# Pair-product matmuls of the last two chunks moved to high/low fp32r parts held in the selection buffers, with the dense feature moved to the last slot

A Trainium2 kernel in raw Bass, reviewed for correctness before it was run.

## The reference

~~~python
import numpy as np
import jax
import jax.numpy as jnp
def _softmax(x, axis=-1):
    return jax.nn.softmax(x, axis=axis)
def _gelu(x):
    return jax.nn.gelu(x, approximate=True)
def _silu(x):
    return jax.nn.silu(x)
def _sigmoid(x):
    return jax.nn.sigmoid(x)
def _layernorm(x, axis=-1, eps=1e-05):
    m = jnp.mean(x, axis=axis, keepdims=True)
    v = jnp.var(x, axis=axis, keepdims=True)
    return (x - m) / jnp.sqrt(v + eps)
def _scatter_add(tgt, idx, src, axis=0):
    return tgt.at[idx].add(src)
def _segment_sum(src, seg, n):
    return jax.ops.segment_sum(src, seg, n)
kernel_name = 'mk_dlrm_tower_d1_rec_r8_207e86'
def setup_inputs(seed: int=0):
    np.random.seed(seed)
    _w = jnp.asarray
    def _rec_inputs():
        import jax
        import jax.numpy as jnp
        _tk = jax.random.key(seed)
        ids = jnp.stack([jax.random.randint(jax.random.fold_in(_tk, 200 + f), (512,), 0, v, jnp.int32) for f, v in enumerate([12500, 125000, 12500, 12500, 1250, 1000, 1000, 1250, 1000, 1250, 1000, 1250, 12500, 12500, 1000, 1250, 1000, 1250, 1000, 1000, 1000, 1250, 1000, 12500, 1000, 1250])], axis=1)
        tbl_0 = 0.05 * jax.random.normal(jax.random.fold_in(_tk, 500 + 0), (12500, 128), jnp.float32)
        tbl_1 = 0.05 * jax.random.normal(jax.random.fold_in(_tk, 500 + 1), (125000, 128), jnp.float32)
        tbl_2 = 0.05 * jax.random.normal(jax.random.fold_in(_tk, 500 + 2), (12500, 128), jnp.float32)
        tbl_3 = 0.05 * jax.random.normal(jax.random.fold_in(_tk, 500 + 3), (12500, 128), jnp.float32)
        tbl_4 = 0.05 * jax.random.normal(jax.random.fold_in(_tk, 500 + 4), (1250, 128), jnp.float32)
        tbl_5 = 0.05 * jax.random.normal(jax.random.fold_in(_tk, 500 + 5), (1000, 128), jnp.float32)
        tbl_6 = 0.05 * jax.random.normal(jax.random.fold_in(_tk, 500 + 6), (1000, 128), jnp.float32)
        tbl_7 = 0.05 * jax.random.normal(jax.random.fold_in(_tk, 500 + 7), (1250, 128), jnp.float32)
        tbl_8 = 0.05 * jax.random.normal(jax.random.fold_in(_tk, 500 + 8), (1000, 128), jnp.float32)
        tbl_9 = 0.05 * jax.random.normal(jax.random.fold_in(_tk, 500 + 9), (1250, 128), jnp.float32)
        tbl_10 = 0.05 * jax.random.normal(jax.random.fold_in(_tk, 500 + 10), (1000, 128), jnp.float32)
        tbl_11 = 0.05 * jax.random.normal(jax.random.fold_in(_tk, 500 + 11), (1250, 128), jnp.float32)
        tbl_12 = 0.05 * jax.random.normal(jax.random.fold_in(_tk, 500 + 12), (12500, 128), jnp.float32)
        tbl_13 = 0.05 * jax.random.normal(jax.random.fold_in(_tk, 500 + 13), (12500, 128), jnp.float32)
        tbl_14 = 0.05 * jax.random.normal(jax.random.fold_in(_tk, 500 + 14), (1000, 128), jnp.float32)
        tbl_15 = 0.05 * jax.random.normal(jax.random.fold_in(_tk, 500 + 15), (1250, 128), jnp.float32)
        tbl_16 = 0.05 * jax.random.normal(jax.random.fold_in(_tk, 500 + 16), (1000, 128), jnp.float32)
        tbl_17 = 0.05 * jax.random.normal(jax.random.fold_in(_tk, 500 + 17), (1250, 128), jnp.float32)
        tbl_18 = 0.05 * jax.random.normal(jax.random.fold_in(_tk, 500 + 18), (1000, 128), jnp.float32)
        tbl_19 = 0.05 * jax.random.normal(jax.random.fold_in(_tk, 500 + 19), (1000, 128), jnp.float32)
        tbl_20 = 0.05 * jax.random.normal(jax.random.fold_in(_tk, 500 + 20), (1000, 128), jnp.float32)
        tbl_21 = 0.05 * jax.random.normal(jax.random.fold_in(_tk, 500 + 21), (1250, 128), jnp.float32)
        tbl_22 = 0.05 * jax.random.normal(jax.random.fold_in(_tk, 500 + 22), (1000, 128), jnp.float32)
        tbl_23 = 0.05 * jax.random.normal(jax.random.fold_in(_tk, 500 + 23), (12500, 128), jnp.float32)
        tbl_24 = 0.05 * jax.random.normal(jax.random.fold_in(_tk, 500 + 24), (1000, 128), jnp.float32)
        tbl_25 = 0.05 * jax.random.normal(jax.random.fold_in(_tk, 500 + 25), (1250, 128), jnp.float32)
        _rk = jax.random.fold_in(_tk, 7)
        r_dense_features = -0.000520686 + 1.00062 * jax.random.normal(jax.random.fold_in(_rk, 101), (512, 128), jnp.float32)
        W_top1 = 0.0405887 * jax.random.normal(jax.random.fold_in(_tk, 801), (607, 512), jnp.float32)
        W_top2 = 0.0441942 * jax.random.normal(jax.random.fold_in(_tk, 802), (512, 256), jnp.float32)
        W_top3 = 0.0625 * jax.random.normal(jax.random.fold_in(_tk, 803), (256, 1), jnp.float32)
        b_top1 = jnp.zeros((512,), jnp.float32)
        b_top2 = jnp.zeros((256,), jnp.float32)
        return (r_dense_features, ids, tbl_0, tbl_1, tbl_2, tbl_3, tbl_4, tbl_5, tbl_6, tbl_7, tbl_8, tbl_9, tbl_10, tbl_11, tbl_12, tbl_13, tbl_14, tbl_15, tbl_16, tbl_17, tbl_18, tbl_19, tbl_20, tbl_21, tbl_22, tbl_23, tbl_24, tbl_25, W_top1, b_top1, W_top2, b_top2, W_top3)
    r_dense_features, ids, tbl_0, tbl_1, tbl_2, tbl_3, tbl_4, tbl_5, tbl_6, tbl_7, tbl_8, tbl_9, tbl_10, tbl_11, tbl_12, tbl_13, tbl_14, tbl_15, tbl_16, tbl_17, tbl_18, tbl_19, tbl_20, tbl_21, tbl_22, tbl_23, tbl_24, tbl_25, W_top1, b_top1, W_top2, b_top2, W_top3 = _rec_inputs()
    def _L0_rec_setup():
        import jax, jax.numpy as jnp
        import numpy as np
        F = 26
        B, D = (2048, 128)
        _IU0, _IU1 = np.triu_indices(F + 1, k=1)
        _IU0 = jnp.asarray(_IU0)
        _IU1 = jnp.asarray(_IU1)
        key = jax.random.key(seed)
        k1, k2 = jax.random.split(key)
        dense_features = jax.random.normal(k1, (B, D), dtype=jnp.float32)
        sparse_features = jax.random.normal(k2, (B, F, D), dtype=jnp.float32)
        return {'dense_features': dense_features, 'sparse_features': sparse_features}
    _L0_rec_all = _L0_rec_setup()
    _L0_rec_in = {k: v for k, v in _L0_rec_all.items() if k in ()}
    del _L0_rec_all
    return {'r_dense_features': r_dense_features, 'ids': ids, 'tbl_0': tbl_0, 'tbl_1': tbl_1, 'tbl_2': tbl_2, 'tbl_3': tbl_3, 'tbl_4': tbl_4, 'tbl_5': tbl_5, 'tbl_6': tbl_6, 'tbl_7': tbl_7, 'tbl_8': tbl_8, 'tbl_9': tbl_9, 'tbl_10': tbl_10, 'tbl_11': tbl_11, 'tbl_12': tbl_12, 'tbl_13': tbl_13, 'tbl_14': tbl_14, 'tbl_15': tbl_15, 'tbl_16': tbl_16, 'tbl_17': tbl_17, 'tbl_18': tbl_18, 'tbl_19': tbl_19, 'tbl_20': tbl_20, 'tbl_21': tbl_21, 'tbl_22': tbl_22, 'tbl_23': tbl_23, 'tbl_24': tbl_24, 'tbl_25': tbl_25, 'W_top1': W_top1, 'b_top1': b_top1, 'W_top2': W_top2, 'b_top2': b_top2, 'W_top3': W_top3}
def reference(r_dense_features, ids, tbl_0, tbl_1, tbl_2, tbl_3, tbl_4, tbl_5, tbl_6, tbl_7, tbl_8, tbl_9, tbl_10, tbl_11, tbl_12, tbl_13, tbl_14, tbl_15, tbl_16, tbl_17, tbl_18, tbl_19, tbl_20, tbl_21, tbl_22, tbl_23, tbl_24, tbl_25, W_top1, b_top1, W_top2, b_top2, W_top3):
    import jax
    import jax.numpy as jnp
    def _L0_rec_ref(dense_features, sparse_features):
        import jax, jax.numpy as jnp
        import numpy as np
        F = 26
        B, D = (2048, 128)
        _IU0, _IU1 = np.triu_indices(F + 1, k=1)
        _IU0 = jnp.asarray(_IU0)
        _IU1 = jnp.asarray(_IU1)
        combined = jnp.concatenate([dense_features[:, None, :], sparse_features], axis=1)
        interactions = jnp.einsum('bfd,bgd->bfg', combined, combined)
        interactions_flat = interactions[:, _IU0, _IU1]
        return jnp.concatenate([dense_features, interactions_flat], axis=1)
    e = jnp.stack([tbl_0[ids[:, 0]], tbl_1[ids[:, 1]], tbl_2[ids[:, 2]], tbl_3[ids[:, 3]], tbl_4[ids[:, 4]], tbl_5[ids[:, 5]], tbl_6[ids[:, 6]], tbl_7[ids[:, 7]], tbl_8[ids[:, 8]], tbl_9[ids[:, 9]], tbl_10[ids[:, 10]], tbl_11[ids[:, 11]], tbl_12[ids[:, 12]], tbl_13[ids[:, 13]], tbl_14[ids[:, 14]], tbl_15[ids[:, 15]], tbl_16[ids[:, 16]], tbl_17[ids[:, 17]], tbl_18[ids[:, 18]], tbl_19[ids[:, 19]], tbl_20[ids[:, 20]], tbl_21[ids[:, 21]], tbl_22[ids[:, 22]], tbl_23[ids[:, 23]], tbl_24[ids[:, 24]], tbl_25[ids[:, 25]]], axis=1)
    z = _L0_rec_ref(r_dense_features, e)
    z = z.reshape(z.shape[0], -1)
    h = jnp.concatenate([z, r_dense_features], axis=1)
    h = jnp.maximum(h @ W_top1 + b_top1, 0.0)
    h = jnp.maximum(h @ W_top2 + b_top2, 0.0)
    y = h @ W_top3
    return y
_drawn_inputs = setup_inputs
def setup_inputs(seed=0):
    import zlib
    import numpy as np
    out = dict(_drawn_inputs(seed))
    spreads = {'b_top1': (0.0, 0.1), 'b_top2': (0.0, 0.1)}
    factors = {}
    for name, (base, spread) in spreads.items():
        noise = np.random.default_rng([zlib.crc32(name.encode()), seed]).standard_normal(out[name].shape)
        drawn = base * np.exp(spread * noise) if base else spread * noise
        out[name] = jnp.asarray(drawn.astype(out[name].dtype))
    for name, factor in factors.items():
        out[name] = (out[name] * factor).astype(out[name].dtype)
    return out
~~~

## The kernel before

This version passed the check below.

~~~python
import concourse.bass as bass
from concourse import mybir
from contextlib import ExitStack
SELECTED = [5, 6, 8, 10, 14, 16, 18, 19, 20]
ROWS_SELECTED = 1000
TABLES = 26
GATHERED = [f for f in range(TABLES) if f not in SELECTED]
FEATURES = TABLES + 1
SLOT_FEATURES = [0] + [1 + f for f in GATHERED + SELECTED]
SHIFTS = (FEATURES + 1) // 2
P = 128
STRIPS = 4
def pair_places():
    seen, places = set(), []
    for slot in range(FEATURES):
        for shift in range(1, SHIFTS + 1):
            a, b = divmod(slot * FEATURES + slot + shift, FEATURES)
            if a >= FEATURES or (min(a, b), max(a, b)) in seen:
                places.append(None)
                continue
            seen.add((min(a, b), max(a, b)))
            low, high = sorted((SLOT_FEATURES[a], SLOT_FEATURES[b]))
            places.append(low * FEATURES - low * (low + 1) // 2 + high - low - 1)
    assert len(seen) == FEATURES * (FEATURES - 1) // 2
    return places
def build_tower(nc, dense_t, ids_gather, ids_select, tables, table_rows, w1_dense, w1_pairs, b1_cols,
                w2_rows, b2_cols, w3_cols, out):
    fp32 = mybir.dt.float32
    fp32r = mybir.dt.float32r
    int32 = mybir.dt.int32
    ALU = mybir.AluOpType
    ACT = mybir.ActivationFunctionType
    D, B = dense_t.shape
    H1 = w1_dense.shape[2]
    H2 = w2_rows.shape[2]
    M1, M2 = H1 // P, H2 // P
    CHUNKS = B // P
    COLS = P // STRIPS
    FOUR = STRIPS * FEATURES
    BLOCKS = 3
    PER_BLOCK = FEATURES // BLOCKS
    PAIR_P = PER_BLOCK * SHIFTS
    SQUARE = FEATURES + 1
    NG, NS = len(GATHERED), len(SELECTED)
    KS = table_rows.shape[2]
    STARTS = list(range(0, NG, 4))
    SIZES = [min(4, NG - s) for s in STARTS]
    GROUPS = len(SIZES)
    FILLS, FILL_COLS = 4, 8
    HALF_COLS = FILL_COLS // 2
    turns = [(c, g) for c in range(CHUNKS) for g in range(GROUPS)]
    index_of = {cg: n for n, cg in enumerate(turns)}
    FIRST_GRAM = max(NS - 1, GROUPS)
    FIRST_PART = 2
    WARM_UP = 12
    RAW = 3
    ctx = ExitStack()
    with ctx:
        def sb(name, shape, dt=fp32):
            return ctx.enter_context(nc.sbuf_tensor(name, shape, dt))
        def pb(name, shape):
            return ctx.enter_context(nc.psum_tensor(name, shape, fp32))
        def sem(name):
            return ctx.enter_context(nc.semaphore(name))
        ids = sb("ids", [P, CHUNKS * NG], int32)
        ids_rep = sb("ids_rep", [P, RAW, B], int32)
        row_int = sb("row_int", [P, KS], int32)
        row_id = sb("row_id", [P, KS])
        minus_row_id = sb("minus_row_id", [P, KS])
        select = [sb(f"select{i}", [P, KS, B], fp32r) for i in range(2)]
        table = sb("table", [P, RAW, KS, D])
        table_hi = [sb(f"table_hi{i}", [P, KS, D], fp32r) for i in range(2)]
        table_lo = [sb(f"table_lo{i}", [P, KS, D], fp32r) for i in range(2)]
        rows = sb("rows", [P, 2, NG, D])
        feats = sb("feats", [D, B, FEATURES])
        dense = sb("dense", [D, B])
        products = sb("products", [FOUR, 2, FOUR, COLS])
        zeros = sb("zeros", [P, B], mybir.dt.bfloat16)
        distance = sb("distance", [P, B])
        pair_rows = sb("pair_rows", [PAIR_P, BLOCKS, P])
        ident = sb("ident", [P, P])
        w1d = sb("w1d", [D, 2, H1])
        w1d_sum = sb("w1d_sum", [D, H1])
        w1p = sb("w1p", [PAIR_P, BLOCKS, H1])
        w2 = sb("w2", [P, M1, H2])
        w3 = sb("w3", [P, M2])
        b1 = sb("b1", [P, M1])
        b2 = sb("b2", [P, M2])
        h1 = sb("h1", [P, M1, P])
        h2 = sb("h2", [P, M2, P])
        y = sb("y", [1, B])
        scratch = nc.dram_tensor("pairs_scratch", (SQUARE, FEATURES, P), fp32, kind="Internal").ap()
        turned = [pb(f"turned{i}", [D, 4, P]) for i in range(2)]
        gram = [pb(f"gram{i}", [P, FILL_COLS, P]) for i in range(2)]
        mlp = [pb(f"mlp{i}", [P, 4, P]) for i in range(2)]
        mlp_of = [mlp if c < CHUNKS - 1 else turned for c in range(CHUNKS)]
        looked_up = [gram[i // 2][:, 4 * (i % 2):4 * (i % 2) + 4, :].rearrange("p k n -> p (k n)")
                     for i in range(4)]
        ids_in = sem("ids_in")
        dense_in = sem("dense_in")
        ids_rep_in = [sem(f"ids_rep_in{i}") for i in range(RAW)]
        table_in = [sem(f"table_in{i}") for i in range(RAW)]
        w1d_in = sem("w1d_in")
        w1p_in = sem("w1p_in")
        w2_in = sem("w2_in")
        small_in = sem("small_in")
        ident_done = sem("ident_done")
        row_int_done = sem("row_int_done")
        row_id_done = sem("row_id_done")
        zeros_done = sem("zeros_done")
        zeros_out = sem("zeros_out")
        w1_summed = sem("w1_summed")
        gathered = [[sem(f"gathered{half}_{n}") for n in range(NG)] for half in range(2)]
        hi_done = sem("hi_done")
        lo_done = sem("lo_done")
        select_done = sem("select_done")
        distance_done = sem("distance_done")
        select_act = sem("select_act")
        table_used = sem("table_used")
        table_placed = sem("table_placed")
        group_turned = sem("group_turned")
        placed_act = sem("placed_act")
        placed_dve = sem("placed_dve")
        dense_placed = sem("dense_placed")
        fill_done = sem("fill_done")
        kept_act = sem("kept_act")
        kept_dve = sem("kept_dve")
        pairs_out = sem("pairs_out")
        pairs_in = [sem(f"pairs_in{j}") for j in range(BLOCKS)]
        last_strip_out = sem("last_strip_out")
        last_block_in = sem("last_block_in")
        layer1_done = sem("layer1_done")
        h1_act = sem("h1_act")
        h1_dve = sem("h1_dve")
        layer2_done = sem("layer2_done")
        h2_act = sem("h2_act")
        h2_dve = sem("h2_dve")
        layer3_done = sem("layer3_done")
        y_done = sem("y_done")
        out_stored = sem("out_stored")
        block = ctx.enter_context(nc.Block())
        def store_strip(engine, c, strip):
            own = slice(FEATURES * strip, FEATURES * (strip + 1))
            return engine.dma_start(scratch[0:FEATURES, :, strip * COLS:(strip + 1) * COLS],
                                    products[own, c % 2, own, :])
        def load_block(engine, j):
            source = bass.AP(scratch.tensor, (PER_BLOCK * j * (FEATURES + 1) + 1) * P,
                             [[(FEATURES + 1) * P, PER_BLOCK], [P, SHIFTS], [1, P]])
            return engine.dma_start(pair_rows[:, j, :], source)
        def keep_half(engine_copy, c, n, half):
            at = n * FILL_COLS + half * HALF_COLS
            return engine_copy(products[:, c % 2, :, at:at + HALF_COLS].rearrange("p q t -> p t q"),
                               gram[n % 2][0:FOUR, half * HALF_COLS:(half + 1) * HALF_COLS, 0:FOUR])
        def group_to_feats(engine_copy, n):
            c, g = turns[n]
            lo, size = STARTS[g] + 1, SIZES[g]
            return engine_copy(feats[:, c * P:(c + 1) * P, lo:lo + size].rearrange("d b f -> d f b"),
                               turned[n % 2][:, 0:size, :])
        def on_vector(n):
            return n >= FIRST_GRAM and n % 2 == 1
        def wait_placed(engine, n):
            engine.wait_ge(placed_act, sum(not on_vector(i) for i in range(n + 1)))
            if any(on_vector(i) for i in range(n + 1)):
                engine.wait_ge(placed_dve, sum(on_vector(i) for i in range(n + 1)))
        @block.sync
        def _(sp):
            sp.dma_start(ids[:, :], ids_gather).then_inc(ids_in, 16)
            for i in range(NS):
                everywhere = ids_select[i:i + 1, :].broadcast_to([P, B])
                if i >= RAW:
                    sp.wait_ge(lo_done, i - RAW + 1)
                    sp.wait_ge(select_done, (KS - 1) * (i - RAW + 1))
                    sp.wait_ge(select_act, i - RAW + 1)
                sp.dma_start(ids_rep[:, i % RAW, :], everywhere).then_inc(ids_rep_in[i % RAW], 16)
                sp.dma_start(table[:, i % RAW, :, :], table_rows[i]).then_inc(table_in[i % RAW], 16)
                if i == RAW:
                    sp.dma_start(dense[:, :], dense_t).then_inc(dense_in, 16)
            sp.dma_start(w1p[:, :, :], w1_pairs).then_inc(w1p_in, 16)
            sp.dma_start(w1d[:, :, :], w1_dense).then_inc(w1d_in, 16)
            sp.dma_start(w2[:, :, :], w2_rows).then_inc(w2_in, 16)
            sp.dma_start(b1[:, :], b1_cols).then_inc(small_in, 16)
            sp.dma_start(b2[:, :], b2_cols).then_inc(small_in, 16)
            sp.dma_start(w3[:, :], w3_cols).then_inc(small_in, 16)
            sp.wait_ge(zeros_done, 1)
            sp.dma_start(scratch[FEATURES, 0:SHIFTS, :],
                         zeros[0:SHIFTS, 0:2 * P].bitcast(fp32)).then_inc(zeros_out, 16)
            sp.wait_ge(zeros_out, 16)
            for c in range(CHUNKS):
                last = c == CHUNKS - 1
                if c >= 1:
                    for j in range(BLOCKS):
                        sp.wait_ge(pairs_in[j], 16 * c)
                sp.wait_ge(kept_act, FILLS * (c + 1))
                sp.wait_ge(kept_dve, FILLS * (c + 1))
                for strip in range(STRIPS - last):
                    store_strip(sp, c, strip).then_inc(pairs_out, 16)
                if c >= 1:
                    sp.wait_ge(layer1_done, 2 * c)
                sp.wait_ge(pairs_out, 16 * (STRIPS * (c + 1) - last))
                if last:
                    sp.wait_ge(last_strip_out, 16)
                for j in range(BLOCKS - last):
                    load_block(sp, j).then_inc(pairs_in[j], 16)
            sp.wait_ge(y_done, CHUNKS)
            sp.dma_start(out, y[:, :]).then_inc(out_stored, 16)
            sp.wait_ge(out_stored, 16)
        @block.gpsimd
        def _(pool):
            pool.iota(row_int[:, :], [[1, KS]], base=0, channel_multiplier=KS).then_inc(row_int_done, 1)
            pool.memset(ident[:, :], 0.0).then_inc(ident_done, 1)
            pool.wait_ge(ident_done, 1)
            pool.affine_select(out=ident[:, :], in_=ident[:, :], compare_op=ALU.not_equal, fill=1.0,
                               base=0, pattern=[[-1, P]], channel_multiplier=1).then_inc(ident_done, 1)
            pool.wait_ge(ids_in, 16)
            for c in range(CHUNKS):
                for n in range(NG):
                    if c >= 2 and n in STARTS:
                        pool.wait_ge(group_turned, index_of[c - 2, STARTS.index(n)] + 1)
                    col = c * NG + n
                    pool.indirect_dma_start(
                        rows[:, c % 2, n, :], None, tables[GATHERED[n]],
                        bass.IndirectOffsetOnAxis(ids[:, col:col + 1], 0)).then_inc(gathered[c % 2][n], 16)
            for j in range(BLOCKS):
                pool.wait_ge(pairs_in[j], 16 * (CHUNKS - 1))
            pool.wait_ge(kept_act, FILLS * CHUNKS)
            pool.wait_ge(kept_dve, FILLS * CHUNKS)
            store_strip(pool, CHUNKS - 1, STRIPS - 1).then_inc(last_strip_out, 16)
            pool.wait_ge(layer1_done, 2 * (CHUNKS - 1))
            pool.wait_ge(pairs_out, 16 * (STRIPS * CHUNKS - 1))
            pool.wait_ge(last_strip_out, 16)
            load_block(pool, BLOCKS - 1).then_inc(last_block_in, 16)
        @block.scalar
        def _(act):
            def split(i):
                act.wait_ge(table_in[i % RAW], 16 * (i // RAW + 1))
                if i >= 2:
                    act.wait_ge(table_used, i - 1)
                nc.scalar.copy(table_hi[i % 2][:, :, :], table[:, i % RAW, :, :]).then_inc(hi_done, 1)
            def select_last(i):
                act.wait_ge(ids_rep_in[i % RAW], 16 * (i // RAW + 1))
                if i >= 1:
                    act.wait_ge(select_act, i)
                nc.scalar.activation(distance[:, :], ids_rep[:, i % RAW, :], ACT.Abs,
                                     bias=minus_row_id[:, KS - 1:KS]).then_inc(distance_done, 1)
                act.wait_ge(distance_done, i + 1)
                nc.scalar.activation(select[i % 2][:, KS - 1, :], distance[:, :], ACT.Relu, bias=1.0,
                                     scale=-1.0).then_inc(select_act, 1)
            def place_dense():
                act.wait_ge(dense_in, 16)
                for c in range(CHUNKS):
                    now = slice(c * P, (c + 1) * P)
                    op = nc.scalar.copy(feats[:, now, 0].rearrange("d (t s) -> d t s", s=STRIPS),
                                        dense[:, now].rearrange("d (s t) -> d t s", s=STRIPS))
                op.then_inc(dense_placed, 1)
            def place_table(i):
                act.wait_ge(table_used, i + 1)
                nc.scalar.copy(feats[:, :, 1 + NG + i], looked_up[i % 4]).then_inc(table_placed, 1)
            def place_group(n):
                act.wait_ge(group_turned, n + 1)
                group_to_feats(nc.scalar.copy, n).then_inc(placed_act, 1)
            def keep(c):
                for n in range(FILLS):
                    act.wait_ge(fill_done, FILLS * c + n + 1)
                    if n == 0 and c >= 2:
                        act.wait_ge(pairs_out, 16 * STRIPS * (c - 1))
                    keep_half(nc.scalar.copy, c, n, 0).then_inc(kept_act, 1)
            def activate1(c):
                act.wait_ge(layer1_done, 2 * c + 1)
                for m in range(M1 // 2):
                    op = nc.scalar.activation(h1[:, m, :], mlp_of[c][0][:, m, :], ACT.Relu, bias=b1[:, m:m + 1])
                op.then_inc(h1_act, 1)
            def activate2(c):
                act.wait_ge(layer2_done, 2 * c + 1)
                nc.scalar.activation(h2[:, 0, :], mlp[0][:, 0, :], ACT.Relu, bias=b2[:, 0:1]).then_inc(h2_act, 1)
                act.wait_ge(layer3_done, c + 1)
                nc.scalar.copy(y[0:1, c * P:(c + 1) * P], mlp[0][0:1, 0, :]).then_inc(y_done, 1)
            split(0)
            act.wait_ge(row_id_done, 2)
            select_last(0)
            split(1)
            select_last(1)
            for i in range(max(NS, FIRST_GRAM + 1)):
                if i < NS:
                    place_table(i)
                if i + 2 < NS:
                    split(i + 2)
                if i >= 1:
                    place_group(i - 1)
                if i + 2 < NS:
                    select_last(i + 2)
                if i == 4:
                    place_dense()
            keep(0)
            act.wait_ge(small_in, 48)
            for c in range(1, CHUNKS):
                if c >= 2:
                    activate1(c - 2)
                for g in range(GROUPS):
                    n = index_of[c, g]
                    if n >= FIRST_GRAM and not on_vector(n):
                        place_group(n)
                if c >= 2:
                    activate2(c - 2)
                keep(c)
            for c in range(CHUNKS - 2, CHUNKS):
                activate1(c)
                activate2(c)
        @block.vector
        def _(dve):
            def make_select(i):
                dve.wait_ge(ids_rep_in[i % RAW], 16 * (i // RAW + 1))
                if i >= 2:
                    dve.wait_ge(table_used, i - 1)
                for k in range(KS - 1):
                    nc.vector.tensor_scalar(select[i % 2][:, k, :], ids_rep[:, i % RAW, :], row_id[:, k:k + 1],
                                            None, ALU.is_equal).then_inc(select_done, 1)
            def split(i):
                dve.wait_ge(hi_done, i + 1)
                nc.vector.tensor_tensor(table_lo[i % 2][:, :, :], table[:, i % RAW, :, :],
                                        table_hi[i % 2][:, :, :].bitcast(fp32), ALU.subtract).then_inc(lo_done, 1)
            def keep(c):
                for n in range(FILLS):
                    dve.wait_ge(fill_done, FILLS * c + n + 1)
                    if n == 0 and c >= 2:
                        dve.wait_ge(pairs_out, 16 * STRIPS * (c - 1))
                    keep_half(nc.vector.tensor_copy, c, n, 1).then_inc(kept_dve, 1)
            def place_group(n):
                dve.wait_ge(group_turned, n + 1)
                group_to_feats(nc.vector.tensor_copy, n).then_inc(placed_dve, 1)
            def rectify1(c):
                dve.wait_ge(layer1_done, 2 * c + 2)
                for m in range(M1 // 2, M1):
                    op = nc.vector.tensor_scalar(h1[:, m, :], mlp_of[c][1][:, m - M1 // 2, :], b1[:, m:m + 1], 0.0,
                                                 ALU.add, ALU.max)
                op.then_inc(h1_dve, 1)
            def rectify2(c):
                dve.wait_ge(layer2_done, 2 * c + 2)
                nc.vector.tensor_scalar(h2[:, 1, :], mlp[1][:, 0, :], b2[:, 1:2], 0.0,
                                        ALU.add, ALU.max).then_inc(h2_dve, 1)
            nc.vector.memset(zeros[:, :], 0.0).then_inc(zeros_done, 1)
            dve.wait_ge(row_int_done, 1)
            nc.vector.tensor_copy(row_id[:, :], row_int[:, :]).then_inc(row_id_done, 1)
            nc.vector.tensor_scalar(minus_row_id[:, :], row_int[:, :], -1.0, None, ALU.mult).then_inc(row_id_done, 1)
            dve.wait_ge(row_id_done, 1)
            for i in range(NS):
                make_select(i)
                split(i)
            dve.wait_ge(w1d_in, 16)
            nc.vector.tensor_tensor(w1d_sum[:, :], w1d[:, 0, :], w1d[:, 1, :], ALU.add).then_inc(w1_summed, 1)
            keep(0)
            dve.wait_ge(small_in, 48)
            for c in range(1, CHUNKS):
                if c >= 2:
                    rectify1(c - 2)
                for g in range(GROUPS):
                    if on_vector(index_of[c, g]):
                        place_group(index_of[c, g])
                    if c >= 2 and g == 1:
                        rectify2(c - 2)
                keep(c)
            for c in range(CHUNKS - 2, CHUNKS):
                rectify1(c)
                rectify2(c)
        @block.tensor
        def _(pe):
            def look_up(i):
                pe.wait_ge(hi_done, i + 1)
                if i >= 4:
                    pe.wait_ge(table_placed, i - 3)
                for k in range(KS):
                    if k < KS - 1:
                        pe.wait_ge(select_done, (KS - 1) * i + k + 1)
                    else:
                        pe.wait_ge(select_act, i + 1)
                    nc.tensor.matmul(looked_up[i % 4], table_hi[i % 2][:, k, :], select[i % 2][:, k, :],
                                     start=(k == 0), stop=False)
                pe.wait_ge(lo_done, i + 1)
                for k in range(KS):
                    op = nc.tensor.matmul(looked_up[i % 4], table_lo[i % 2][:, k, :], select[i % 2][:, k, :],
                                          start=False, stop=(k == KS - 1))
                op.then_inc(table_used, 1)
            def turn(n):
                c, g = turns[n]
                if n >= 2:
                    wait_placed(pe, n - 2)
                for i in range(SIZES[g]):
                    pe.wait_ge(gathered[c % 2][STARTS[g] + i], 16 * (c // 2 + 1))
                    op = nc.tensor.transpose(turned[n % 2][:, i, :], rows[:, c % 2, STARTS[g] + i, :], ident[:, :])
                op.then_inc(group_turned, 1)
            def grams(c):
                wait_placed(pe, GROUPS * (c + 1) - 1)
                if c == 0:
                    pe.wait_ge(table_placed, NS)
                    pe.wait_ge(dense_placed, 1)
                for n in range(FILLS):
                    if FILLS * c + n >= 2:
                        pe.wait_ge(kept_act, FILLS * c + n - 1)
                        pe.wait_ge(kept_dve, FILLS * c + n - 1)
                    for k in range(FILL_COLS):
                        at = c * P + (n * FILL_COLS + k) * STRIPS
                        four = feats[:, at:at + STRIPS, :].rearrange("d s f -> d (s f)")
                        op = nc.tensor.matmul(gram[n % 2][0:FOUR, k, 0:FOUR], four, four, start=True, stop=True)
                    op.then_inc(fill_done, 1)
            def layer1(c, blocks):
                for k in blocks:
                    if k == 0:
                        if c == 0:
                            pe.wait_ge(w1_summed, 1)
                            pe.wait_ge(w1p_in, 16)
                            pe.wait_ge(w2_in, 16)
                            pe.wait_ge(small_in, 48)
                        elif c < CHUNKS - 1:
                            pe.wait_ge(y_done, c)
                        weights, moving = w1d_sum[:, :], dense[:, c * P:(c + 1) * P]
                    else:
                        if k == BLOCKS and c == CHUNKS - 1:
                            pe.wait_ge(last_block_in, 16)
                        else:
                            pe.wait_ge(pairs_in[k - 1], 16 * (c + 1))
                        weights, moving = w1p[:, k - 1, :], pair_rows[:, k - 1, :]
                    for m in range(M1):
                        op = nc.tensor.matmul(mlp_of[c][m // 2][:, m % 2, :], weights[:, m * P:(m + 1) * P], moving,
                                              start=(k == 0 and m % 2 == 0), stop=(k == BLOCKS),
                                              skip_group_check=True)
                        if k == BLOCKS and m % 2:
                            op.then_inc(layer1_done, 1)
            def layer2(c):
                pe.wait_ge(h1_act, c + 1)
                if c == CHUNKS - 1:
                    pe.wait_ge(y_done, c)
                for m in range(M2):
                    for k in range(M1):
                        if m == 0 and k == M1 // 2:
                            pe.wait_ge(h1_dve, c + 1)
                        op = nc.tensor.matmul(mlp[m][:, 0, :], w2[:, k, m * P:(m + 1) * P], h1[:, k, :],
                                              start=(k == 0), stop=(k == M1 - 1))
                    op.then_inc(layer2_done, 1)
            def layer3(c):
                for k in range(M2):
                    pe.wait_ge(h2_act if k == 0 else h2_dve, c + 1)
                    op = nc.tensor.matmul(mlp[0][0:1, 0, :], w3[:, k:k + 1], h2[:, k, :],
                                          start=(k == 0), stop=(k == M2 - 1))
                op.then_inc(layer3_done, 1)
            pe.wait_ge(zeros_done, 1)
            for _ in range(WARM_UP):
                nc.tensor.matmul(mlp[1][:, :, :].rearrange("p m n -> p (m n)"), zeros[:, 0:P], zeros[:, :],
                                 start=True, stop=True)
            pe.wait_ge(ident_done, 2)
            for i in range(max(NS, FIRST_GRAM + 1)):
                if i < NS:
                    look_up(i)
                if i >= 1:
                    turn(i - 1)
            grams(0)
            for c in range(1, CHUNKS):
                if c >= 2:
                    layer1(c - 2, range(BLOCKS + 1))
                for g in range(GROUPS):
                    if c >= 2 and g == FIRST_PART:
                        layer2(c - 2)
                    if index_of[c, g] >= FIRST_GRAM:
                        turn(index_of[c, g])
                if c >= 2:
                    layer3(c - 2)
                grams(c)
            layer1(CHUNKS - 2, range(BLOCKS + 1))
            layer1(CHUNKS - 1, [0])
            layer2(CHUNKS - 2)
            layer3(CHUNKS - 2)
            layer1(CHUNKS - 1, range(1, BLOCKS + 1))
            layer2(CHUNKS - 1)
            layer3(CHUNKS - 1)
def kernel(**inputs):
    import numpy as np
    import concourse.bacc as bacc
    from concourse import mybir
    from concourse.bass_utils import run_bass_kernel_spmd
    w1 = np.asarray(inputs["W_top1"])
    w2 = np.asarray(inputs["W_top2"])
    x = np.asarray(inputs["r_dense_features"])
    ids = np.asarray(inputs["ids"])
    batch, d = x.shape
    n_pairs = FEATURES * (FEATURES - 1) // 2
    h1, h2 = w2.shape
    w1_places = np.stack([np.zeros_like(w1[0]) if row is None else w1[d + row] for row in pair_places()])
    ids_cts = ids.reshape(batch // P, STRIPS, P // STRIPS, TABLES).transpose(0, 2, 1, 3)
    ks = -(-ROWS_SELECTED // P)
    table_rows = np.stack([
        np.concatenate([np.asarray(inputs[f"tbl_{f}"]), np.zeros((ks * P - ROWS_SELECTED, d), np.float32)])
        for f in SELECTED]).reshape(len(SELECTED), P, ks, d)
    arrays = {
        "dense_t": x.T,
        "ids_gather": ids_cts[..., GATHERED].reshape(batch // P, P, -1).transpose(1, 0, 2).reshape(P, -1),
        "ids_select": ids_cts[..., SELECTED].reshape(batch, -1).T,
        "table_rows": table_rows,
        "w1_dense": np.stack([w1[0:d], w1[d + n_pairs:]], axis=1),
        "w1_pairs": w1_places.reshape(3, -1, h1).transpose(1, 0, 2),
        "b1": np.asarray(inputs["b_top1"]).reshape(h1 // P, P).T,
        "w2": w2.reshape(h1 // P, P, h2).transpose(1, 0, 2),
        "b2": np.asarray(inputs["b_top2"]).reshape(h2 // P, P).T,
        "w3": np.asarray(inputs["W_top3"]).reshape(h2 // P, P).T,
    }
    for f in GATHERED:
        arrays[f"tbl_{f}"] = np.asarray(inputs[f"tbl_{f}"])
    arrays = {f"in_{name}": np.ascontiguousarray(a) for name, a in arrays.items()}
    nc = bacc.Bacc("TRN2", target_bir_lowering=False, num_devices=1)
    aps = {name[3:]: nc.dram_tensor(name, a.shape, mybir.dt.from_np(a.dtype), kind="ExternalInput").ap()
           for name, a in arrays.items()}
    out = nc.dram_tensor("out", (1, batch), mybir.dt.float32, kind="ExternalOutput").ap()
    build_tower(nc, aps["dense_t"], aps["ids_gather"], aps["ids_select"],
                {f: aps[f"tbl_{f}"] for f in GATHERED}, aps["table_rows"], aps["w1_dense"], aps["w1_pairs"],
                aps["b1"], aps["w2"], aps["b2"], aps["w3"], out)
    result = run_bass_kernel_spmd(nc, [arrays], core_ids=[0])
    return result.results[0]["out"].reshape(batch, 1)
~~~

## The change

For chunks 2 and 3 the Gram matmuls stop using plain fp32 and use fp32r operands instead. Each feature is split into a rounded high part and a remainder, and the product is formed as hi·hi + hi·lo + lo·hi in PSUM. The parts occupy the two `select` buffers, which are free once the table look-ups end. ScalarE writes the high parts, VectorE subtracts to get the low parts, and the dense feature moves to slot 26 so that the columns already on chip (looked-up tables and dense) form one run from `NG`.

~~~diff
--- before.py
+++ after.py
@@ -5,9 +5,9 @@
 ROWS_SELECTED = 1000
 TABLES = 26
 GATHERED = [f for f in range(TABLES) if f not in SELECTED]
 FEATURES = TABLES + 1
-SLOT_FEATURES = [0] + [1 + f for f in GATHERED + SELECTED]
+SLOT_FEATURES = [1 + f for f in GATHERED + SELECTED] + [0]
 SHIFTS = (FEATURES + 1) // 2
 P = 128
 STRIPS = 4
 def pair_places():
@@ -51,10 +51,12 @@
     turns = [(c, g) for c in range(CHUNKS) for g in range(GROUPS)]
     index_of = {cg: n for n, cg in enumerate(turns)}
     FIRST_GRAM = max(NS - 1, GROUPS)
     FIRST_PART = 2
+    SPLIT_FROM = 2
     WARM_UP = 12
     RAW = 3
+    assert P * FEATURES <= KS * B
     ctx = ExitStack()
     with ctx:
         def sb(name, shape, dt=fp32):
             return ctx.enter_context(nc.sbuf_tensor(name, shape, dt))
@@ -72,8 +74,10 @@
         table_hi = [sb(f"table_hi{i}", [P, KS, D], fp32r) for i in range(2)]
         table_lo = [sb(f"table_lo{i}", [P, KS, D], fp32r) for i in range(2)]
         rows = sb("rows", [P, 2, NG, D])
         feats = sb("feats", [D, B, FEATURES])
+        parts_hi, parts_lo = [select[i][:, :, :].rearrange("p k n -> p (k n)")[:, 0:P * FEATURES]
+                              .rearrange("p (b f) -> p b f", f=FEATURES) for i in range(2)]
         dense = sb("dense", [D, B])
         products = sb("products", [FOUR, 2, FOUR, COLS])
         zeros = sb("zeros", [P, B], mybir.dt.bfloat16)
         distance = sb("distance", [P, B])
@@ -120,8 +124,11 @@
         table_placed = sem("table_placed")
         group_turned = sem("group_turned")
         placed_act = sem("placed_act")
         placed_dve = sem("placed_dve")
+        own_high = sem("own_high")
+        own_low = sem("own_low")
+        low_placed = sem("low_placed")
         dense_placed = sem("dense_placed")
         fill_done = sem("fill_done")
         kept_act = sem("kept_act")
         kept_dve = sem("kept_dve")
@@ -152,14 +159,16 @@
             return engine_copy(products[:, c % 2, :, at:at + HALF_COLS].rearrange("p q t -> p t q"),
                                gram[n % 2][0:FOUR, half * HALF_COLS:(half + 1) * HALF_COLS, 0:FOUR])
         def group_to_feats(engine_copy, n):
             c, g = turns[n]
-            lo, size = STARTS[g] + 1, SIZES[g]
-            return engine_copy(feats[:, c * P:(c + 1) * P, lo:lo + size].rearrange("d b f -> d f b"),
-                               turned[n % 2][:, 0:size, :])
+            lo, size = STARTS[g], SIZES[g]
+            to = parts_hi if c >= SPLIT_FROM else feats[:, c * P:(c + 1) * P, :]
+            return engine_copy(to[:, :, lo:lo + size].rearrange("d b f -> d f b"), turned[n % 2][:, 0:size, :])
         def on_vector(n):
-            return n >= FIRST_GRAM and n % 2 == 1
+            return FIRST_GRAM <= n < GROUPS * SPLIT_FROM and n % 2 == 1
         def wait_placed(engine, n):
+            if n >= GROUPS * SPLIT_FROM:
+                engine.wait_ge(low_placed, n - GROUPS * SPLIT_FROM + 1)
             engine.wait_ge(placed_act, sum(not on_vector(i) for i in range(n + 1)))
             if any(on_vector(i) for i in range(n + 1)):
                 engine.wait_ge(placed_dve, sum(on_vector(i) for i in range(n + 1)))
         @block.sync
@@ -248,17 +257,23 @@
             def place_dense():
                 act.wait_ge(dense_in, 16)
                 for c in range(CHUNKS):
                     now = slice(c * P, (c + 1) * P)
-                    op = nc.scalar.copy(feats[:, now, 0].rearrange("d (t s) -> d t s", s=STRIPS),
+                    op = nc.scalar.copy(feats[:, now, FEATURES - 1].rearrange("d (t s) -> d t s", s=STRIPS),
                                         dense[:, now].rearrange("d (s t) -> d t s", s=STRIPS))
                 op.then_inc(dense_placed, 1)
             def place_table(i):
                 act.wait_ge(table_used, i + 1)
-                nc.scalar.copy(feats[:, :, 1 + NG + i], looked_up[i % 4]).then_inc(table_placed, 1)
+                nc.scalar.copy(feats[:, :, NG + i], looked_up[i % 4]).then_inc(table_placed, 1)
             def place_group(n):
                 act.wait_ge(group_turned, n + 1)
                 group_to_feats(nc.scalar.copy, n).then_inc(placed_act, 1)
+            def split_own(c):
+                if c == SPLIT_FROM:
+                    act.wait_ge(table_used, NS)
+                else:
+                    act.wait_ge(fill_done, FILLS * c)
+                nc.scalar.copy(parts_hi[:, :, NG:], feats[:, c * P:(c + 1) * P, NG:]).then_inc(own_high, 1)
             def keep(c):
                 for n in range(FILLS):
                     act.wait_ge(fill_done, FILLS * c + n + 1)
                     if n == 0 and c >= 2:
@@ -292,16 +307,20 @@
                     place_dense()
             keep(0)
             act.wait_ge(small_in, 48)
             for c in range(1, CHUNKS):
+                if c > SPLIT_FROM:
+                    split_own(c)
                 if c >= 2:
                     activate1(c - 2)
                 for g in range(GROUPS):
                     n = index_of[c, g]
                     if n >= FIRST_GRAM and not on_vector(n):
                         place_group(n)
                 if c >= 2:
                     activate2(c - 2)
+                if c == SPLIT_FROM - 1:
+                    split_own(c + 1)
                 keep(c)
             for c in range(CHUNKS - 2, CHUNKS):
                 activate1(c)
                 activate2(c)
@@ -317,8 +336,19 @@
             def split(i):
                 dve.wait_ge(hi_done, i + 1)
                 nc.vector.tensor_tensor(table_lo[i % 2][:, :, :], table[:, i % RAW, :, :],
                                         table_hi[i % 2][:, :, :].bitcast(fp32), ALU.subtract).then_inc(lo_done, 1)
+            def split_own(c):
+                dve.wait_ge(own_high, c - SPLIT_FROM + 1)
+                nc.vector.tensor_tensor(parts_lo[:, :, NG:], feats[:, c * P:(c + 1) * P, NG:],
+                                        parts_hi[:, :, NG:].bitcast(fp32), ALU.subtract).then_inc(own_low, 1)
+            def split_group(n):
+                dve.wait_ge(placed_act, sum(not on_vector(i) for i in range(n + 1)))
+                lo, size = STARTS[turns[n][1]], SIZES[turns[n][1]]
+                group_lo, group_hi = [part[:, :, lo:lo + size].rearrange("d b f -> d f b")
+                                      for part in (parts_lo, parts_hi)]
+                nc.vector.tensor_tensor(group_lo, turned[n % 2][:, 0:size, :], group_hi.bitcast(fp32),
+                                        ALU.subtract).then_inc(low_placed, 1)
             def keep(c):
                 for n in range(FILLS):
                     dve.wait_ge(fill_done, FILLS * c + n + 1)
                     if n == 0 and c >= 2:
@@ -349,15 +379,21 @@
             nc.vector.tensor_tensor(w1d_sum[:, :], w1d[:, 0, :], w1d[:, 1, :], ALU.add).then_inc(w1_summed, 1)
             keep(0)
             dve.wait_ge(small_in, 48)
             for c in range(1, CHUNKS):
+                if c > SPLIT_FROM:
+                    split_own(c)
                 if c >= 2:
                     rectify1(c - 2)
                 for g in range(GROUPS):
                     if on_vector(index_of[c, g]):
                         place_group(index_of[c, g])
+                    if c >= SPLIT_FROM:
+                        split_group(index_of[c, g])
                     if c >= 2 and g == 1:
                         rectify2(c - 2)
+                if c == SPLIT_FROM - 1:
+                    split_own(c + 1)
                 keep(c)
             for c in range(CHUNKS - 2, CHUNKS):
                 rectify1(c)
                 rectify2(c)
@@ -391,16 +427,27 @@
                 wait_placed(pe, GROUPS * (c + 1) - 1)
                 if c == 0:
                     pe.wait_ge(table_placed, NS)
                     pe.wait_ge(dense_placed, 1)
+                if c >= SPLIT_FROM:
+                    pe.wait_ge(own_high, c - SPLIT_FROM + 1)
+                    pe.wait_ge(own_low, c - SPLIT_FROM + 1)
                 for n in range(FILLS):
                     if FILLS * c + n >= 2:
                         pe.wait_ge(kept_act, FILLS * c + n - 1)
                         pe.wait_ge(kept_dve, FILLS * c + n - 1)
                     for k in range(FILL_COLS):
-                        at = c * P + (n * FILL_COLS + k) * STRIPS
-                        four = feats[:, at:at + STRIPS, :].rearrange("d s f -> d (s f)")
-                        op = nc.tensor.matmul(gram[n % 2][0:FOUR, k, 0:FOUR], four, four, start=True, stop=True)
+                        at = (n * FILL_COLS + k) * STRIPS
+                        place = gram[n % 2][0:FOUR, k, 0:FOUR]
+                        if c < SPLIT_FROM:
+                            four = feats[:, c * P + at:c * P + at + STRIPS, :].rearrange("d s f -> d (s f)")
+                            op = nc.tensor.matmul(place, four, four, start=True, stop=True)
+                        else:
+                            hi, lo = [part[:, at:at + STRIPS, :].rearrange("d s f -> d (s f)")
+                                      for part in (parts_hi, parts_lo)]
+                            nc.tensor.matmul(place, hi, hi, start=True, stop=False)
+                            nc.tensor.matmul(place, hi, lo, start=False, stop=False)
+                            op = nc.tensor.matmul(place, lo, hi, start=False, stop=True)
                     op.then_inc(fill_done, 1)
             def layer1(c, blocks):
                 for k in blocks:
                     if k == 0:
~~~

## The check

The check is the build for the chip, then a run in the instruction-level simulator with its race detector on. The run must end, and the outputs must be finite and agree with the reference within bounds. The ways it can end:

A. it passes
B. a data race: two accesses to the same memory (SBUF, PSUM or DRAM) that nothing orders, a PSUM bank conflict among them
C. a semaphore race: a wait that different increments can meet, or an increment or clear that is not ordered with a wait and can change what the wait sees
D. deadlock or hang: instructions wait on each other for ever, whether the build finds the cycle, the simulator stops, or the run times out
E. NaN or inf turns up in an output or on the way
F. wrong values: finite, but they differ from the reference by more than the check allows
G. a read of memory that was never written or still holds another tile's data, or an access out of bounds
H. the build refuses the kernel: no space, an operand or instruction that the hardware rules do not allow, or a check of the builder such as low-precision accumulation
I. the chip stops the program with an error

## The review, before the run

Sizes: B=512, CHUNKS=4, NG=17, NS=9, KS=8, GROUPS=5, FIRST_GRAM=8. The split covers turns 10 to 19, and `on_vector` is now true only for n=9.

**Reuse of `select` as `parts_hi`/`parts_lo`.** A part needs 128·27=3456 of the 4096 columns. The last PE readers are look-ups 8 (`select[0]`) and 7 (`select[1]`). ScalarE passes `act.wait_ge(table_used, NS)` before its first write to `parts_hi`. VectorE first writes `parts_lo` after `own_high` ≥ 1, which inherits that order. `select_last` wrote columns from 3584 up, outside the parts.

**Same-engine read of `feats` in `split_own`.** ScalarE wrote columns 17 to 26 through `place_table` and `place_dense`, and waits on neither semaphore itself. But `keep(0)` waits on `fill_done`, and `grams(0)` on PE waited for `table_placed` ≥ 9 and `dense_placed` ≥ 1. The writes are therefore ordered before `split_own(2)`. VectorE inherits this through `own_high`.

**High to low.** `split_group(n)` waits for `placed_act` ≥ sum(not on_vector). For n=10 that is 10: turns 0 to 8 plus turn 10. At n=19 it is 19, the total ScalarE produces. This wait covers both `parts_hi` and the transpose in `turned`.

**`turned` banks.** ScalarE and then VectorE read `turned[n % 2]`, one after the other. PE rewrites it at turn n+2, after `wait_placed`, which now adds `low_placed` ≥ n−9. Ten increments meet a largest wait of 10. Layer 1 of chunk 3 also writes `turned`, but it follows `grams(3)`, which waited on `wait_placed(pe, 19)`.

**Parts reused by chunk 3.** ScalarE overwrites `parts_hi` after `fill_done` ≥ 12. `grams(2)` itself waited for `low_placed` ≥ 5 and `own_low` ≥ 1, so VectorE's reads of the high part are also finished. VectorE overwrites `parts_lo` only after `keep(2)` and `own_high` ≥ 2. Concurrent accesses by the two engines touch disjoint interleaved columns, as the earlier version's mixed-engine `place_group` writes already did.

**Deadlock.**
- In trip 1, `split_own(2)` needs only look-ups that are already done, and VectorE then needs `own_high` ≥ 1.
- In trip 2, VectorE reaches `rectify2(0)` after `split_group(11)`. PE issues `layer2(0)` after `turn(11)` and before `turn(12)`, so there is no cycle.
- `turn(14)` needs `split_group(12)`, which follows `rectify2(0)`, whose input PE has already issued.
- In trip 3, `split_own(3)` comes after `keep(2)`, so its fill wait is already met.

**Semaphores.** Each new semaphore has one incrementing engine in program order and is never cleared.

**PSUM accumulation.** For each k the three matmuls run start, middle, stop before the next k starts. The next start clears written-bits across the 2 KiB bank, as the Trainium skill's page on PSUM describes, but the earlier k is already complete and its data stays. The `kept_act`/`kept_dve` waits are unchanged.

**Layout and coverage.** Slots 0–16 are gathered, 17–25 selected and 26 dense, matching `lo = STARTS[g]`, `NG + i` and `FEATURES - 1`. `pair_places` derives the weight rows from `SLOT_FEATURES`, so the permutation carries through. Group columns plus `NG:` fill all 27 columns of both parts. The local `at` matches the chunk-local part layout.

**Numerics.** Only lo·lo and the rounding of lo are lost, both second order in the fp32r rounding. hi·lo + lo·hi is symmetric, so either order of a pair works.

**Build rules.** Every writer of these bytes outputs fp32r, as `table_hi` and `table_lo` already do. Each `tensor_tensor` takes at most one PSUM input. Operands are 108 contiguous columns, an even count, at offsets that are multiples of 432 bytes. No SBUF tensor is added, and three more semaphores leave the total below the 256 on the core, of which some are reserved.

The least trusted place is builder acceptance of the new forms: fp32r matmuls of 108×108, and `group_hi.bitcast(fp32)` on a view whose last step is 27. The bitcast keeps the element size, and the operands are contiguous and even, so nothing shown forbids either.

Chances: A 87%, B 3%, C 1%, D 1%, E 0.5%, F 2%, G 0.5%, H 4.5%, I 0.5%.

Forecast: A

## The result

The version passed the check.

## Which parts matter

Each of these was run through the same check:

- the change without its part at lines 358 to 402 (from `if c >= 2 and g == 1:`) of the kernel before: deadlocked ("DeadlockException: Deadlock detected! / simulate(): machine quiescent with 10 timeline(s) still parked — deadlock: /   core 0 I-1217: parked on SemWait { wait: SyncWait { sync_type: semaphore, id: 164, ant_name: Some("low_placed"), wait_mode: sem_ge_imm, wait_value: Some(1), wait_reg: None }, receive_overhead_ns: 12 }")

## Why

**Freeing `turned` after two readers.** From turn 10 on, two engines read each transposed group. ScalarE copies the high part, then VectorE subtracts it. PE next rewrites `turned[n % 2]` at turn n+2, or in chunk 3's layer 1 for the last two groups, and `wait_placed`, which stands before both, now includes `engine.wait_ge(low_placed, n - GROUPS * SPLIT_FROM + 1)`.

The run with one part left out shows that this wait is live. That part holds VectorE's `split_group(index_of[c, g])` call, the trip-1 `split_own(c + 1)` call on VectorE, and the new waits and matmuls in `grams`. The line in `wait_placed` stayed.

In code order on PE, turns 10 and 11 call `wait_placed(8)` and `wait_placed(9)`, which ask nothing of `low_placed`. Turn 12 (trip c=2, g=2) calls `wait_placed(10)` and asks for 1. The only increment is in `split_group`, whose first call belongs on VectorE at c=2, g=0. With that call gone nothing raises the semaphore, and the simulator reported a timeline parked on `low_placed` with `wait_value: Some(1)`.

In the full version, `split_group(10)` waits for `placed_act` ≥ 10. That needs turn 10, which PE has issued before turn 12, so no cycle forms. Ten increments meet a largest wait of 10.

**High part before low part.** `split_group` waits for `placed_act` ≥ sum(not on_vector), and VectorE's `split_own` waits for `own_high`. The counts hold because `on_vector` is now bounded by `GROUPS * SPLIT_FROM`, so ScalarE writes every high part of turns 10 to 19. Without the bound, VectorE would write turn 11's high part itself, and the `placed_act` wait would not cover it (not run).

**Parts over `select`.** Each part uses 3456 of 4096 columns, which the new assert checks. ScalarE waits for `table_used` ≥ 9 before its first write, and VectorE inherits this through `own_high`. ScalarE had already met that count in `place_table(8)`, so here the explicit wait repeats an order that exists.

**Chunk 3 over chunk 2.** The position of `split_own` in the loop matters more than its wait. `split_own(3)` runs at the head of trip 3, after `keep(2)`, which has already waited for `fill_done` ≥ 12.

Hoisting it before `keep(2)`, as `split_own(2)` stands before `keep(1)`, would hang (not run). ScalarE would stop at `fill_done` ≥ 12 with `kept_act` at 8. PE in `grams(2)` would stop at n=2, asking `kept_act` ≥ 9 with `fill_done` at 10. The condition `c == SPLIT_FROM - 1` limits the early call to the first split chunk.

**Accumulation and values.** For each k the three matmuls run start, middle, stop on one engine. A later start in the same bank clears written-bits, not data, so finished blocks stay. Dropping either cross term would leave a first-order rounding error (not run). The slot order reaches the weights through `SLOT_FEATURES`.

**Not settled.** The run with the part missing hung before its outputs could be compared, so it says nothing of the numerics. That run also left out the `own_high` and `own_low` waits in `grams` and the cross terms, but by code order PE stops at turn 12, before `grams(2)`. No run removes those waits, the `placed_act` wait or a cross term alone. The size of the error margin is not shown.

## On a chip

The pass leaves open whether silicon rounds fp32r operands as the simulator does, and whether three fp32r matmuls per block are faster than the fp32 one; nothing shown settles either. ScalarE and VectorE now read the same `turned` bank, and the Trainium skill's page on PSUM says that overlapping accesses by two engines to one bank and quadrant raise a collision error; the code keeps them apart with the `placed_act`, `group_turned` and `low_placed` waits.

## The review in hindsight

The forecast was right. The deciding step was the paragraph on the `turned` banks, which named `low_placed` as the new release condition, counted ten increments against a largest wait of 10, and put the demand for group n's release at turn n+2. The run with a part left out parked on exactly that semaphore. The deadlock paragraph then placed `split_group(11)`, `rectify2(0)`, `layer2(0)` and `turn(12)` in code order, which rules out the most plausible cycle.

One omission is small. The review rests the reuse on the `table_used` and `fill_done` waits in `split_own`, which is correct, and its deadlock list notes that the look-ups "are already done" and that "its fill wait is already met". It does not spell out that the same call placed before `keep(2)` would hang in trip 2. Its least trusted place, acceptance by the builder, proved no obstacle.

## What to carry to other kernels

When a second engine starts to read a buffer, the wait that lets the producer rewrite it must cover the second reader too. Count that semaphore's increments against its largest wait, and find the first trip that asks for it: here the run without the incrementing calls parked at a wait for 1. Then place the increment and the wait in each engine's code order, to see that the increment a wait asks for does not depend on work behind that same wait.
